# A change to a kernel

A Trainium2 kernel in Tile for eight cores. Each change is traced through the code before it is run; then its result is given, and at the end why.

## The inputs

From the reference program:

~~~python
kernel_name = 'mk_adj_resnorm_d4_adj_256_89f9fb'
~~~

The reference program's inputs, by name, type and shape, before any split over the cores:

~~~text
x: bfloat16 [16, 1024, 256]
adj: bfloat16 [16, 1024, 1024]
L0_gnn_W_q: bfloat16 [256, 256]
L0_gnn_W_k: bfloat16 [256, 256]
L0_gnn_W_v: bfloat16 [256, 256]
L0_gnn_W_e: bfloat16 [8, 1]
L0_gnn_W_o: bfloat16 [256, 256]
L1_gnn_gamma: bfloat16 [256]
L1_gnn_beta: bfloat16 [256]
L1_gnn_W_self: bfloat16 [256, 256]
L1_gnn_W_neigh: bfloat16 [256, 256]
L2_gnn_W_rel: bfloat16 [256, 256]
L2_gnn_b_rel: bfloat16 [256]
L2_gnn_W_root: bfloat16 [256, 256]
L2_gnn_ln_gamma: bfloat16 [256]
L2_gnn_ln_beta: bfloat16 [256]
L3_gnn_eps: bfloat16 [1]
L3_gnn_W1: bfloat16 [256, 512]
L3_gnn_b1: bfloat16 [512]
L3_gnn_W2: bfloat16 [512, 256]
L3_gnn_b2: bfloat16 [256]
~~~

## The kernel

This version passes the check below.

~~~python
from collections import deque
from contextlib import ExitStack
import concourse.bass as bass
from concourse import mybir
from concourse.masks import make_identity
BF = mybir.dt.bfloat16
F32 = mybir.dt.float32
I32 = mybir.dt.int32
ACT = mybir.ActivationFunctionType
ALU = mybir.AluOpType
PSUM = bass.MemoryType.PSUM
BIG = 1e30
EPS = 1e-5
NB, T, D, H, HD = 2, 8, 256, 8, 32
IB = 256
DVE_HEADS = ((3,), (2, 3))
def input_shard_spec():
    ax = ("core_a", "core_b", "hbm")
    return {"x": (ax, None, None), "adj": (ax, None, None)}
def kernel(tc, ins, outs):
    with ExitStack() as es:
        _body(tc, tc.nc, ins, outs, es)
def _body(tc, nc, ins, outs, es):
    nc.scalar.preload_act_table_set("natural_log_exp_and_others")
    const = es.enter_context(tc.tile_pool(name="const", bufs=1))
    sb = es.enter_context(tc.tile_pool(name="sb", bufs=2))
    small = es.enter_context(tc.tile_pool(name="small", bufs=4))
    ps_ = es.enter_context(tc.tile_pool(name="ps", bufs=1, space=PSUM))
    def bank(shape, dt, tag="mm"):
        return ps_.tile(shape, dt, name=tag, tag=tag, bufs={"sc": 5, "mm": 2, "acc": 1}[tag])
    xnat = [const.tile([128, T, D], BF, name=f"x0_{b}") for b in range(NB)]
    nat = {}
    def load_x(b):
        nc.sync.dma_start(out=xnat[b][:], in_=ins["x"][b].rearrange("(p t) f -> p t f", t=T))
    def load_adj(b, c):
        nat[b, c] = sb.tile([128, 2, 1024], BF, name="nat", tag="nat", bufs=3)
        nc.sync.dma_start(out=nat[b, c][:], in_=ins["adj"][b].rearrange("(p t) j -> p t j", t=T)[:, 2 * c : 2 * c + 2, :])
    def load_w(name, kt, cols, eng):
        w = const.tile([128, kt, cols], BF, name="w_" + name)
        eng.dma_start(out=w[:], in_=ins[name].rearrange("(k p) o -> p k o", p=128))
        return w
    load_x(0)
    wk, wq, wv = (load_w("L0_gnn_W_" + c, 2, D, nc.scalar) for c in "kqv")
    load_adj(0, 0)
    we_b = const.tile([128, H], BF, name="we_b")
    nc.gpsimd.dma_start(out=we_b[:], in_=ins["L0_gnn_W_e"].rearrange("h o -> (o h)").partition_broadcast(128))
    ident = const.tile([128, 128], BF, name="ident")
    make_identity(nc, ident[:])
    load_adj(0, 1)
    wo = load_w("L0_gnn_W_o", 2, D, nc.sync)
    load_adj(0, 2)
    load_adj(0, 3)
    ones = const.tile([128, 1], BF, name="ones")
    nc.vector.memset(ones[:], 1.0)
    eps_t = const.tile([128, 1], F32, name="eps_t")
    nc.vector.memset(eps_t[:], EPS)
    vx = [const.tile([128, T, H, HD + 1], BF, name=f"vx{b}") for b in range(NB)]
    for b in range(NB):
        nc.gpsimd.memset(vx[b][:, :, :, HD : HD + 1], 1.0)
    wef = const.tile([128, H], F32, name="wef")
    neg = const.tile([128, H], F32, name="neg")
    sgn = const.tile([128, H], F32, name="sgn")
    negi = const.tile([1, H], I32, name="negi")
    diag = const.tile([128, H, 128], BF, name="diag")
    nc.vector.tensor_copy(out=wef[:], in_=we_b[:])
    nc.vector.tensor_scalar(out=neg[:], in0=wef[:], scalar1=0.0, scalar2=None, op0=ALU.is_lt)
    nc.vector.tensor_copy(out=negi[:], in_=neg[0:1, :])
    nc.vector.tensor_scalar(out=sgn[:], in0=neg[:], scalar1=-2.0, scalar2=1.0, op0=ALU.mult, op1=ALU.add)
    nc.vector.tensor_tensor(out=wef[:], in0=wef[:], in1=sgn[:], op=ALU.mult)
    nc.vector.tensor_scalar(out=wef[:], in0=wef[:], scalar1=1e-20, scalar2=None, op0=ALU.max)
    nc.vector.tensor_tensor(out=wef[:], in0=wef[:], in1=sgn[:], op=ALU.mult)
    wT = {}
    def w_transpose(nm, w, eng):
        ps = bank([128, 2, D], BF, "sc")
        for kt in range(2):
            for ot in range(2):
                nc.tensor.transpose(ps[:, kt, ot * 128 : (ot + 1) * 128], w[:, ot, kt * 128 : (kt + 1) * 128], ident[:])
        wT[nm] = const.tile([128, 2, D], BF, name=f"wT{nm}")
        eng(out=wT[nm][:], in_=ps[:])
    adjT = [const.tile([128, T, 1024], BF, name=f"adjT{b}") for b in range(NB)]
    qT = [const.tile([128, 2, 1024], BF, name=f"qT{b}") for b in range(NB)]
    kT = [const.tile([128, 2, 1024], BF, name=f"kT{b}") for b in range(NB)]
    s_in = [const.tile([128, T], F32, name=f"s_in{b}") for b in range(NB)]
    s_out = [const.tile([128, T], F32, name=f"s_out{b}") for b in range(NB)]
    apn = {}
    xT = [None] * NB
    def cp(e, out, in_):
        (nc.scalar.copy if e == "A" else nc.vector.tensor_copy)(out=out, in_=in_)
    def x_transpose(b, tag, e):
        xT[b] = sb.tile([128, 2, 1024], BF, name="xT", tag="xT", bufs=1)
        for f in range(2):
            ps = bank([128, 1024], BF, tag)
            for t in range(T):
                nc.tensor.transpose(ps[:, t * 128 : (t + 1) * 128], xnat[b][:, t, f * 128 : (f + 1) * 128], ident[:])
            cp(e[f], xT[b][:, f, :], ps[:])
    def proj(b, nm, hg, ih, tag, e):
        dst = (qT if nm == "q" else kT)[b]
        ps = bank([128, 512], F32, tag)
        sl = slice(ih * 512, (ih + 1) * 512)
        for k in range(2):
            nc.tensor.matmul(ps[:], wT[nm][:, k, hg * 128 : (hg + 1) * 128], xT[b][:, k, sl], start=(k == 0), stop=(k == 1))
        if nm == "k":
            cp(e, dst[:, hg, sl], ps[:])
        elif e == "A":
            nc.scalar.mul(out=dst[:, hg, sl], in_=ps[:], mul=HD**-0.5)
        else:
            nc.vector.tensor_scalar(out=dst[:, hg, sl], in0=ps[:], scalar1=HD**-0.5, scalar2=None, op0=ALU.mult)
    def vproj(b, j2, tag, e):
        ps = bank([128, 2, D], F32, tag)
        for u in range(2):
            for k in range(2):
                jt = j2 * 2 + u
                nc.tensor.matmul(ps[:, u, :], xT[b][:, k, jt * 128 : (jt + 1) * 128], wT["v"][:, k, :], start=(k == 0), stop=(k == 1))
        for u in range(2):
            cp(e, vx[b][:, j2 * 2 + u, :, 0:HD], ps[:, u, :].rearrange("p (h d) -> p h d", d=HD))
    def adj_tile(b, c, u, tag, e, pool_an):
        if u == 0:
            apn[b, c] = sb.tile([128, 2, T, IB], BF, name="apn", tag="apn", bufs=2)
        ps = bank([128, T, 128], BF, tag)
        for tj in range(T):
            nc.tensor.transpose(ps[:, tj, :], nat[b, c][:, u, bass.DynSlice(tj, 128, T)], ident[:])
        t = 2 * c + u
        cs = slice(t * 128, (t + 1) * 128)
        us = slice(u * 128, (u + 1) * 128)
        cp(e, adjT[b][:, :, cs], ps[:])
        m = sb.tile([128, T, 128], BF, name="msk", tag="msk", bufs=2)
        nc.vector.tensor_scalar(out=m[:], in0=adjT[b][:, :, cs], scalar1=0.0, scalar2=-BIG, op0=ALU.is_equal, op1=ALU.mult)
        nc.vector.tensor_tensor(out=apn[b, c][:, 0, :, us], in0=adjT[b][:, :, cs], in1=m[:], op=ALU.add)
        (nc.gpsimd if pool_an else nc.vector).tensor_tensor(out=apn[b, c][:, 1, :, us], in0=adjT[b][:, :, cs], in1=m[:], op=ALU.subtract)
    def degrees(b, c):
        ps = bank([128, T + 2], F32, "mm")
        n = 0
        for tj in range(T):
            for u in range(2):
                nc.tensor.matmul(ps[:, tj : tj + 1], nat[b, c][:, u, bass.DynSlice(tj, 128, T)], ones[:], start=(n == 0), stop=False, skip_group_check=True)
                n += 1
        for u in range(2):
            for jt in range(T):
                nc.tensor.matmul(ps[:, T + u : T + u + 1], adjT[b][:, jt, (2 * c + u) * 128 : (2 * c + u + 1) * 128], ones[:], start=False, stop=(n == 31), skip_group_check=True)
                n += 1
        if c == 0:
            nc.vector.tensor_copy(out=s_out[b][:], in_=ps[:, 0:T])
        else:
            nc.vector.tensor_tensor(out=s_out[b][:], in0=ps[:, 0:T], in1=s_out[b][:], op=ALU.add)
        inv_sqrt(s_in[b][:, 2 * c : 2 * c + 2], ps[:, T : T + 2], 1.0, 2)
    def inv_sqrt(dst, src, sg, n):
        z = small.tile([128, n], F32, name="z", tag=f"z{n}")
        nc.vector.tensor_scalar(out=z[:], in0=src, scalar1=0.0, scalar2=None, op0=ALU.is_equal)
        nc.vector.tensor_tensor(out=dst, in0=src, in1=z[:], op=ALU.add)
        nc.scalar.activation(out=dst, in_=dst, func=ACT.Ln)
        nc.scalar.activation(out=dst, in_=dst, func=ACT.Exp, scale=-0.5)
        nc.vector.tensor_scalar(out=z[:], in0=z[:], scalar1=-sg, scalar2=sg, op0=ALU.mult, op1=ALU.add)
        nc.vector.tensor_tensor(out=dst, in0=dst, in1=z[:], op=ALU.mult)
    att = {}
    rs = [const.tile([128, 4, 2, 2, 4], F32, name=f"rs{b}") for b in range(NB)]
    def attention(b):
        pend = deque()
        def av(n):
            while len(pend) > n:
                ib, hg, jp, r, p, acc = pend.popleft()
                for u in range(2):
                    for it in range(2):
                        first = jp == 0 and u == 0 and r == 0 and it == 0
                        last = jp == 3 and u == 1 and r == 3 and it == 1
                        if first:
                            acc.append(bank([128, 2, 4, HD + 1], F32, "acc"))
                        nc.tensor.matmul(acc[0][:, it, r, :], p[:, u, it * 128 : (it + 1) * 128], vx[b][:, jp * 2 + u, hg * 4 + r, :],
                                         start=first, stop=last, skip_group_check=True)
                if jp == 3 and r == 3:
                    w = rs[b][:, ib, hg, :, :]
                    nc.vector.reciprocal(out=w, in_=acc[0][:, :, :, HD])
                    nc.vector.tensor_tensor(out=att[b, ib][:, :, hg * 128 : (hg + 1) * 128].rearrange("p t (h d) -> p t h d", d=HD),
                                            in0=acc[0][:, :, :, 0:HD], in1=w.unsqueeze(3).to_broadcast([128, 2, 4, HD]), op=ALU.mult)
        for ib in range(4):
            isl = slice(ib * IB, (ib + 1) * IB)
            att[b, ib] = sb.tile([128, 2, D], BF, name="att", tag="att", bufs=3)
            for hg in range(2):
                acc = []
                for jp in range(4):
                    j0 = jp * 2
                    lag = len(pend)
                    sc = [None] * 4
                    def bias(r, sel):
                        return apn[b, ib][:, bass.ds(sel[hg * 4 + r], 1), j0 : j0 + 2, :].rearrange("p o j i -> p (o j) i")
                    for r in range(4):
                        sc[r] = bank([128, 2, IB], F32, "sc")
                        if r not in DVE_HEADS[b]:
                            nc.tensor.matmul(sc[r][:], diag[:, hg * 4 + r, :], bias(r, sel_pe), start=True, stop=False, skip_group_check=True)
                        if r < 3:
                            lag -= 1
                            av(max(lag, 2))
                    for u in range(2):
                        for r in range(4):
                            nc.tensor.matmul(sc[r][:, u, :], kT[b][32 * r : 32 * r + 32, hg, (j0 + u) * 128 : (j0 + u + 1) * 128],
                                             qT[b][32 * r : 32 * r + 32, hg, isl], start=(u == 0 and r in DVE_HEADS[b]), stop=(u == 1),
                                             tile_position=(32 * r, 0), skip_group_check=True)
                    av(2)
                    for r in range(4):
                        h = hg * 4 + r
                        if r in DVE_HEADS[b]:
                            nc.vector.scalar_tensor_tensor(out=sc[r][:], in0=bias(r, sel_dve), scalar=wef[:, h : h + 1], in1=sc[r][:], op0=ALU.mult, op1=ALU.add)
                    for r in range(4):
                        p = sb.tile([128, 2, IB], BF, name="P", tag="P", bufs=8)
                        nc.scalar.activation(out=p[:], in_=sc[r][:], func=ACT.Exp)
                        pend.append((ib, hg, jp, r, p, acc))
                    yield
        av(0)
        yield
    def ln(y, xo, xh=None, act=True):
        st = small.tile([128, 2, 6], F32, name="st", tag="st")
        mv = small.tile([128, 2, 2], F32, name="mv", tag="mv")
        rstd = small.tile([128, 2], F32, name="rstd", tag="rstd")
        nmr = small.tile([128, 2], F32, name="nmr", tag="nmr")
        for u in range(2):
            nc.vector.bn_stats(out=st[:, u, :], in_=y[:, u, :])
            nc.vector.bn_aggr(out=mv[:, u, :], in_=st[:, u, :])
        nc.scalar.activation(out=rstd[:], in_=mv[:, :, 1], func=ACT.Ln, bias=eps_t[:])
        nc.scalar.activation(out=rstd[:], in_=rstd[:], func=ACT.Exp, scale=-0.5)
        nc.vector.scalar_tensor_tensor(out=nmr[:], in0=mv[:, :, 0], scalar=-1.0, in1=rstd[:], op0=ALU.mult, op1=ALU.mult)
        for u in range(2):
            if act:
                nc.scalar.activation(out=xo[:, u, :], in_=y[:, u, :], func=ACT.Identity, scale=rstd[:, u : u + 1], bias=nmr[:, u : u + 1])
            else:
                nc.vector.tensor_scalar(out=xo[:, u, :], in0=y[:, u, :], scalar1=rstd[:, u : u + 1], scalar2=nmr[:, u : u + 1], op0=ALU.mult, op1=ALU.add)
        if xh is not None:
            r2 = small.tile([128, 2], F32, name="r2", tag="r2")
            nc.vector.tensor_tensor(out=r2[:], in0=rstd[:], in1=rstd[:], op=ALU.mult)
            nc.vector.tensor_tensor(out=r2[:], in0=r2[:], in1=mv[:, :, 1], op=ALU.mult)
            nc.scalar.activation(out=r2[:], in_=r2[:], func=ACT.Ln, bias=eps_t[:])
            nc.scalar.activation(out=r2[:], in_=r2[:], func=ACT.Exp, scale=-0.5)
            for u in range(2):
                nc.vector.tensor_scalar(out=xh[:, u, :], in0=xo[:, u, :], scalar1=r2[:, u : u + 1], scalar2=None, op0=ALU.mult)
    class Lazy(dict):
        def __init__(self, tag, shape, bufs):
            self.tag, self.shape, self.bufs = tag, shape, bufs
        def __missing__(self, b):
            self[b] = sb.tile(self.shape, BF, name=self.tag, tag=self.tag, bufs=self.bufs)
            return self[b]
    x1 = x2 = x3 = xo4 = Lazy("xs", [128, T, D], 2)
    hT = [Lazy("hT", [128, 2, 1024], 2)] * 2
    us = [Lazy("us", [128, T, D], 3) for _ in range(2)]
    W = {}
    def tsl(c):
        return slice(2 * c, 2 * c + 2)
    def to_T(b, l, c, src, g, be):
        ps = bank([128, 2, 256], BF)
        for f in range(2):
            for u in range(2):
                nc.tensor.transpose(ps[:, f, u * 128 : (u + 1) * 128], src[:, u, f * 128 : (f + 1) * 128], ident[:])
        for f in range(2):
            nc.vector.tensor_scalar(out=hT[l][b][:, f, c * 256 : (c + 1) * 256], in0=ps[:, f, :], scalar1=g[:, f : f + 1], scalar2=be[:, f : f + 1], op0=ALU.mult, op1=ALU.add)
    def post(b, c):
        ps = bank([128, 2, 256], BF)
        for f in range(2):
            for u in range(2):
                nc.tensor.transpose(ps[:, f, u * 128 : (u + 1) * 128], att[b, c][:, u, f * 128 : (f + 1) * 128], ident[:])
        aT = sb.tile([128, 2, 256], BF, name="aT", tag="aT")
        nc.vector.tensor_copy(out=aT[:], in_=ps[:])
        yield
        ps = bank([128, 2, D], F32)
        for u in range(2):
            for k in range(2):
                nc.tensor.matmul(ps[:, u, :], aT[:, k, u * 128 : (u + 1) * 128], wT["o"][:, k, :], start=(k == 0), stop=(k == 1))
        y = sb.tile([128, 2, D], F32, name="y", tag="y", bufs=2)
        nc.vector.tensor_tensor(out=y[:], in0=ps[:], in1=xnat[b][:, tsl(c), :], op=ALU.add)
        xh = sb.tile([128, 2, D], BF, name="xh", tag="xh", bufs=3)
        ln(y, x1[b][:, tsl(c), :], xh)
        yield
        to_T(b, 0, c, xh, W["g1"], W["be1"])
        yield
        ps = bank([128, 2, D], F32)
        for u in range(2):
            for k in range(2):
                t = 2 * c + u
                nc.tensor.matmul(ps[:, u, :], hT[0][b][:, k, t * 128 : (t + 1) * 128], W["wn"][:, k, :], start=(k == 0), stop=(k == 1))
        for u in range(2):
            t = 2 * c + u
            nc.vector.tensor_scalar(out=us[0][b][:, t, :], in0=ps[:, u, :], scalar1=s_in[b][:, t : t + 1], scalar2=None, op0=ALU.mult)
        yield
    def layer1(b):
        inv_sqrt(s_out[b][:], s_out[b][:], -1.0, T)
        for c in range(4):
            w = sb.tile([128, 2, D], F32, name="w", tag="w", bufs=2)
            ps = bank([128, 2, D], F32)
            for u in range(2):
                t = 2 * c + u
                for k in range(2):
                    nc.tensor.matmul(ps[:, u, :], hT[0][b][:, k, t * 128 : (t + 1) * 128], W["wsum"][:, k, :], start=(k == 0), stop=(k == 1))
            nc.scalar.copy(out=w[:], in_=ps[:])
            yield
            ps = bank([128, 2, D], F32)
            for u in range(2):
                t = 2 * c + u
                for jt in range(T):
                    nc.tensor.matmul(ps[:, u, :], adjT[b][:, jt, t * 128 : (t + 1) * 128], us[0][b][:, jt, :], start=(jt == 0), stop=(jt == T - 1))
                yield
            for u in range(2):
                t = 2 * c + u
                nc.vector.scalar_tensor_tensor(out=w[:, u, :], in0=ps[:, u, :], scalar=s_out[b][:, t : t + 1], in1=w[:, u, :], op0=ALU.mult, op1=ALU.add)
            a = sb.tile([128, 2, D], F32, name="a", tag="a", bufs=2)
            nc.scalar.activation(out=a[:], in_=w[:], func=ACT.Abs)
            nc.scalar.activation(out=a[:], in_=a[:], func=ACT.Exp, scale=-1.0)
            nc.scalar.activation(out=a[:], in_=a[:], func=ACT.Ln, bias=1.0)
            nc.vector.scalar_tensor_tensor(out=w[:], in0=w[:], scalar=0.0, in1=x1[b][:, tsl(c), :], op0=ALU.max, op1=ALU.add)
            y = sb.tile([128, 2, D], F32, name="y", tag="y", bufs=2)
            nc.vector.tensor_tensor(out=y[:], in0=w[:], in1=a[:], op=ALU.add)
            xh = sb.tile([128, 2, D], BF, name="xh", tag="xh", bufs=3)
            ln(y, x2[b][:, tsl(c), :], xh)
            yield
            to_T(b, 1, c, xh, W["g2"], W["be2"])
            yield
            ps = bank([128, 2, D], F32)
            for u in range(2):
                t = 2 * c + u
                for k in range(2):
                    nc.tensor.matmul(ps[:, u, :], hT[1][b][:, k, t * 128 : (t + 1) * 128], W["wrel"][:, k, :], start=(k == 0), stop=(k == 1))
            nc.scalar.copy(out=us[1][b][:, tsl(c), :], in_=ps[:])
            yield
    def layer2(b):
        for c in range(4):
            xx = sb.tile([128, 2, D], BF, name="xx", tag="xx", bufs=2)
            nc.gpsimd.tensor_tensor(out=xx[:], in0=x2[b][:, tsl(c), :], in1=x2[b][:, tsl(c), :], op=ALU.add)
            ps = bank([128, 2, D], F32)
            for u in range(2):
                t = 2 * c + u
                nc.tensor.matmul(ps[:, u, :], one_row[:], W["brel"][:], start=True, stop=False)
                for k in range(2):
                    nc.tensor.matmul(ps[:, u, :], hT[1][b][:, k, t * 128 : (t + 1) * 128], W["wroot"][:, k, :], start=False, stop=False)
                for jt in range(T):
                    nc.tensor.matmul(ps[:, u, :], adjT[b][:, jt, t * 128 : (t + 1) * 128], us[1][b][:, jt, :], start=False, stop=(jt == T - 1))
                yield
            y = sb.tile([128, 2, D], F32, name="y", tag="y", bufs=2)
            nc.vector.scalar_tensor_tensor(out=y[:], in0=ps[:], scalar=0.0, in1=xx[:], op0=ALU.max, op1=ALU.add)
            ln(y, x3[b][:, tsl(c), :])
            yield
    def layer3(b):
        h3 = sb.tile([128, 2, 1024], BF, name="h3", tag="xT", bufs=1)
        hid = {}
        def agg(ih, f):
            ps = bank([128, 512], F32)
            for jt in range(T):
                nc.tensor.matmul(ps[:], x3[b][:, jt, f * 128 : (f + 1) * 128], adjT[b][:, jt, ih * 512 : (ih + 1) * 512], start=(jt == 0), stop=False)
            for u in range(4):
                nc.tensor.matmul(ps[:, u * 128 : (u + 1) * 128], x3[b][:, ih * 4 + u, f * 128 : (f + 1) * 128], W["eident"][:], start=False, stop=(u == 3))
            cp("AD"[f], h3[:, f, ih * 512 : (ih + 1) * 512], ps[:])
        def hidden(ih, m):
            if m == 0:
                hid[ih] = sb.tile([128, 4, 512], BF, name="hid", tag="hid", bufs=1)
            isl = slice(ih * 512, (ih + 1) * 512)
            ps = bank([128, 512], F32)
            for k in range(2):
                nc.tensor.matmul(ps[:], W["w1"][:, k, m * 128 : (m + 1) * 128], h3[:, k, isl], start=(k == 0), stop=(k == 1))
            if m % 2 == 0:
                nc.scalar.activation(out=hid[ih][:, m, :], in_=ps[:], func=ACT.Relu, bias=W["b1"][:, m : m + 1])
            else:
                nc.vector.tensor_scalar(out=hid[ih][:, m, :], in0=ps[:], scalar1=W["b1"][:, m : m + 1], scalar2=0.0, op0=ALU.add, op1=ALU.max)
        def final(c):
            xb = sb.tile([128, 2, D], F32, name="xb", tag="xb", bufs=2)
            nc.gpsimd.tensor_tensor(out=xb[:], in0=x3[b][:, tsl(c), :], in1=W["b2"][:].unsqueeze(1).to_broadcast([128, 2, D]), op=ALU.add)
            ps = bank([128, 2, D], F32)
            for u in range(2):
                t = 2 * c + u
                for m in range(4):
                    nc.tensor.matmul(ps[:, u, :], hid[c // 2][:, m, (t % 4) * 128 : (t % 4 + 1) * 128], W["w2"][:, m, :], start=(m == 0), stop=(m == 3))
            y = sb.tile([128, 2, D], F32, name="y", tag="y", bufs=2)
            nc.vector.tensor_tensor(out=y[:], in0=ps[:], in1=xb[:], op=ALU.add)
            ln(y, xo4[b][:, tsl(c), :])
        for args in ((0, 0), (0, 1), (1, 0)):
            agg(*args)
            yield
        for m in range(4):
            hidden(0, m)
            yield
        agg(1, 1)
        yield
        for c in range(2):
            final(c)
            yield
        gather(b, 0)
        for m in range(4):
            hidden(1, m)
            yield
        for c in range(2, 4):
            final(c)
            yield
        gather(b, 1)
        yield
    dst = outs[0].rearrange("(r b) (p t) f -> b p r (t f)", b=NB, t=T)
    def gather(b, hf):
        ev = sb.tile([128, 8, 4 * D], BF, name="ev", tag="ev", bufs=1)
        with tc.collective(replica_groups=[list(range(8))], shared_outs=[ev[:]], sems=1) as cc:
            (recv,) = cc.sems
            n = cc.remote_dma_broadcast_einops(ev[:], xo4[b][:, hf * 4 : hf * 4 + 4, :].rearrange("p t f -> p (t f)"), remote_sem=recv, repeat="R p f -> S p R f")
            cc.wait_inc(recv, n, acquire=[ev[:]])
        for q in range(2):
            nc.sync.dma_start(out=dst[b][:, 4 * q : 4 * q + 4, hf * 4 * D : (hf + 1) * 4 * D], in_=ev[:, 4 * q : 4 * q + 4, :])
    x_transpose(0, "sc", "AD")
    w_transpose("k", wk, nc.scalar.copy)
    w_transpose("q", wq, nc.vector.tensor_copy)
    for hg in range(2):
        proj(0, "q", hg, 0, "sc", "D")
        for ih in range(2):
            proj(0, "k", hg, ih, "sc", "A")
    w_transpose("v", wv, nc.scalar.copy)
    for j2 in range(4):
        vproj(0, j2, "sc", "A")
    for u in range(2):
        adj_tile(0, 0, u, "sc", "A", False)
    for h in range(H):
        nc.vector.tensor_scalar(out=diag[:, h, :], in0=ident[:], scalar1=wef[:, h : h + 1], scalar2=None, op0=ALU.mult)
    sel_pe = [nc.tensor.value_load(negi[0:1, h : h + 1], min_val=0, max_val=1) for h in range(H)]
    dve_h = set(DVE_HEADS[0]) | set(DVE_HEADS[1])
    sel_dve = {h: nc.vector.value_load(negi[0:1, h : h + 1], min_val=0, max_val=1) for h in range(H) if h % 4 in dve_h}
    for hg in range(2):
        proj(0, "q", hg, 1, "sc", "D")
    w_transpose("o", wo, nc.vector.tensor_copy)
    one_row = const.tile([128, 128], BF, name="one_row")
    def load_rest():
        load_x(1)
        W["wn"], W["ws"] = load_w("L1_gnn_W_neigh", 2, D, nc.gpsimd), load_w("L1_gnn_W_self", 2, D, nc.gpsimd)
        def load_vec(name, kt):
            v = const.tile([128, kt], BF, name="v_" + name)
            nc.gpsimd.dma_start(out=v[:], in_=ins[name].rearrange("(k p) -> p k", p=128))
            vf = const.tile([128, kt], F32, name="vf_" + name)
            nc.gpsimd.tensor_copy(out=vf[:], in_=v[:])
            return vf
        W["g1"], W["be1"] = load_vec("L1_gnn_gamma", 2), load_vec("L1_gnn_beta", 2)
        W["wsum"] = const.tile([128, 2, D], BF, name="wsum")
        nc.gpsimd.tensor_tensor(out=W["wsum"][:], in0=W["ws"][:], in1=W["wn"][:], op=ALU.add)
        W["wrel"], W["wroot"] = load_w("L2_gnn_W_rel", 2, D, nc.gpsimd), load_w("L2_gnn_W_root", 2, D, nc.gpsimd)
        W["w1"], W["w2"] = load_w("L3_gnn_W1", 2, 512, nc.gpsimd), load_w("L3_gnn_W2", 4, D, nc.gpsimd)
        W["g2"], W["be2"] = load_vec("L2_gnn_ln_gamma", 2), load_vec("L2_gnn_ln_beta", 2)
        W["b1"] = load_vec("L3_gnn_b1", 4)
        W["b2"] = const.tile([128, D], BF, name="b2")
        nc.gpsimd.dma_start(out=W["b2"][:], in_=ins["L3_gnn_b2"][:].partition_broadcast(128))
        W["brel"] = const.tile([128, D], BF, name="brel")
        nc.gpsimd.memset(W["brel"][:], 0.0)
        nc.gpsimd.dma_start(out=W["brel"][0:1, :], in_=ins["L2_gnn_b_rel"][:].unsqueeze(0))
        nc.gpsimd.memset(one_row[:], 0.0)
        nc.gpsimd.memset(one_row[0:1, :], 1.0)
        epsb = const.tile([128, 1], BF, name="epsb")
        nc.gpsimd.dma_start(out=epsb[:], in_=ins["L3_gnn_eps"][:].partition_broadcast(128))
        eps1 = const.tile([128, 1], F32, name="eps1")
        nc.gpsimd.tensor_scalar(out=eps1[:], in0=epsb[:], scalar1=1.0, scalar2=None, op0=ALU.add)
        W["eident"] = const.tile([128, 128], BF, name="eident")
        nc.gpsimd.tensor_scalar(out=W["eident"][:], in0=ident[:], scalar1=eps1[:], scalar2=None, op0=ALU.mult)
    def call(fn, *a):
        fn(*a)
        yield
    def seq(*gens):
        for g in gens:
            yield from g
    def prep_chunk(b, c):
        for u in range(2):
            yield from call(adj_tile, b, c, u, "mm", "D", True)
        yield from call(degrees, b, c)
        if b == 0:
            load_adj(1, c)
    def prep_x1():
        yield from call(x_transpose, 1, "mm", "DD")
        for nm in "kq":
            for hg in range(2):
                for ih in range(2):
                    yield from call(proj, 1, nm, hg, ih, "mm", "D")
        for j2 in range(4):
            yield from call(vproj, 1, j2, "mm", "D")
    queue = deque()
    def background(n):
        while n > 0 and queue:
            try:
                next(queue[0])
                n -= 1
            except StopIteration:
                queue.popleft()
    def run(att_gen, steps, per):
        acc = 0.0
        for _ in range(steps):
            next(att_gen, None)
            acc += per
            background(int(acc))
            acc -= int(acc)
    load_rest()
    a0, a1 = attention(0), attention(1)
    queue.extend([call(degrees, 0, 0), call(load_adj, 1, 0), prep_chunk(0, 1)])
    run(a0, 8, 0.8)
    background(100)
    queue.extend([prep_chunk(0, 2), prep_x1()])
    run(a0, 2, 1.25)
    queue.appendleft(post(0, 0))
    run(a0, 6, 1.25)
    queue.appendleft(prep_chunk(0, 3))
    run(a0, 2, 2.0)
    queue.appendleft(post(0, 1))
    queue.append(prep_chunk(1, 0))
    run(a0, 8, 2.0)
    queue.appendleft(post(0, 2))
    run(a0, 7, 2.0)
    background(100)
    queue.extend([post(0, 3), prep_chunk(1, 1), layer1(0)])
    run(a1, 8, 2.2)
    queue.appendleft(prep_chunk(1, 2))
    run(a1, 2, 2.2)
    queue.appendleft(post(1, 0))
    queue.extend([layer2(0), layer3(0)])
    run(a1, 6, 2.2)
    queue.appendleft(prep_chunk(1, 3))
    run(a1, 2, 2.2)
    queue.appendleft(post(1, 1))
    run(a1, 8, 2.2)
    queue.appendleft(post(1, 2))
    run(a1, 7, 2.2)
    for _ in seq(post(1, 3), layer1(1), layer2(1), layer3(1)):
        background(1)
    background(1000)
~~~

## The check

Each version is built for the chip and then run in the instruction-level simulator with its race detector on. The run must end, and the outputs must be finite and agree with the reference within bounds. A version can fail by a data race, a semaphore race, a deadlock, NaN or inf, wrong values, a read of memory that it has not written, or a refusal by the build. The simulator fills memory that was never written with NaN and refuses most reads of bytes that still belong to an earlier tile. Tile gives a tile its slot at its first write; tiles of one tag take their slots in the order in which the code first writes them, while other ready work may be reordered; a deadlock over slots is found when the kernel is built.

## Change 1, to the kernel above

~~~diff
--- before.py
+++ after.py
@@ -13,7 +13,7 @@
 EPS = 1e-5
 NB, T, D, H, HD = 2, 8, 256, 8, 32
 IB = 256
-DVE_HEADS = ((3,), (2, 3))
+DVE_HEADS = ((), (3,))
 def input_shard_spec():
     ax = ("core_a", "core_b", "hbm")
     return {"x": (ax, None, None), "adj": (ax, None, None)}
@@ -35,43 +35,55 @@
     def load_adj(b, c):
         nat[b, c] = sb.tile([128, 2, 1024], BF, name="nat", tag="nat", bufs=3)
         nc.sync.dma_start(out=nat[b, c][:], in_=ins["adj"][b].rearrange("(p t) j -> p t j", t=T)[:, 2 * c : 2 * c + 2, :])
-    def load_w(name, kt, cols, eng):
-        w = const.tile([128, kt, cols], BF, name="w_" + name)
+    def load_w(name, kt, cols, eng, temp=False):
+        w = sb.tile([128, kt, cols], BF, name="P", tag="P", bufs=8) if temp else const.tile([128, kt, cols], BF, name="w_" + name)
         eng.dma_start(out=w[:], in_=ins[name].rearrange("(k p) o -> p k o", p=128))
         return w
     load_x(0)
-    wk, wq, wv = (load_w("L0_gnn_W_" + c, 2, D, nc.scalar) for c in "kqv")
+    we_b = const.tile([128, H], BF, name="we_b")
+    nc.scalar.dma_start(out=we_b[:], in_=ins["L0_gnn_W_e"].rearrange("h o -> (o h)").partition_broadcast(128))
+    wk, wq = (load_w("L0_gnn_W_" + c, 2, D, nc.scalar, True) for c in "kq")
     load_adj(0, 0)
-    we_b = const.tile([128, H], BF, name="we_b")
-    nc.gpsimd.dma_start(out=we_b[:], in_=ins["L0_gnn_W_e"].rearrange("h o -> (o h)").partition_broadcast(128))
+    wv = load_w("L0_gnn_W_v", 2, D, nc.scalar, True)
+    load_adj(0, 1)
+    wo = load_w("L0_gnn_W_o", 2, D, nc.sync, True)
+    load_adj(0, 2)
+    warm = sb.tile([128, 512], BF, name="P", tag="P", bufs=8)
+    nc.gpsimd.memset(warm[:], 0.0)
     ident = const.tile([128, 128], BF, name="ident")
     make_identity(nc, ident[:])
-    load_adj(0, 1)
-    wo = load_w("L0_gnn_W_o", 2, D, nc.sync)
-    load_adj(0, 2)
-    load_adj(0, 3)
-    ones = const.tile([128, 1], BF, name="ones")
-    nc.vector.memset(ones[:], 1.0)
+    pow2 = const.tile([128, H], F32, name="pow2")
+    for h in range(H):
+        nc.gpsimd.memset(pow2[:, h : h + 1], float(1 << h))
     eps_t = const.tile([128, 1], F32, name="eps_t")
-    nc.vector.memset(eps_t[:], EPS)
+    nc.gpsimd.memset(eps_t[:], EPS)
     vx = [const.tile([128, T, H, HD + 1], BF, name=f"vx{b}") for b in range(NB)]
     for b in range(NB):
         nc.gpsimd.memset(vx[b][:, :, :, HD : HD + 1], 1.0)
     wef = const.tile([128, H], F32, name="wef")
     neg = const.tile([128, H], F32, name="neg")
     sgn = const.tile([128, H], F32, name="sgn")
-    negi = const.tile([1, H], I32, name="negi")
+    mask = const.tile([128, 1], F32, name="mask")
+    maski = const.tile([128, 1], I32, name="maski")
     diag = const.tile([128, H, 128], BF, name="diag")
-    nc.vector.tensor_copy(out=wef[:], in_=we_b[:])
-    nc.vector.tensor_scalar(out=neg[:], in0=wef[:], scalar1=0.0, scalar2=None, op0=ALU.is_lt)
-    nc.vector.tensor_copy(out=negi[:], in_=neg[0:1, :])
-    nc.vector.tensor_scalar(out=sgn[:], in0=neg[:], scalar1=-2.0, scalar2=1.0, op0=ALU.mult, op1=ALU.add)
-    nc.vector.tensor_tensor(out=wef[:], in0=wef[:], in1=sgn[:], op=ALU.mult)
-    nc.vector.tensor_scalar(out=wef[:], in0=wef[:], scalar1=1e-20, scalar2=None, op0=ALU.max)
-    nc.vector.tensor_tensor(out=wef[:], in0=wef[:], in1=sgn[:], op=ALU.mult)
+    def edge_weights():
+        nc.vector.tensor_copy(out=wef[:], in_=we_b[:])
+        nc.vector.tensor_scalar(out=neg[:], in0=wef[:], scalar1=0.0, scalar2=None, op0=ALU.is_lt)
+        nc.vector.tensor_scalar(out=sgn[:], in0=neg[:], scalar1=-2.0, scalar2=1.0, op0=ALU.mult, op1=ALU.add)
+        nc.vector.tensor_tensor(out=neg[:], in0=neg[:], in1=pow2[:], op=ALU.mult)
+        nc.vector.reduce_sum(out=mask[:], in_=neg[:], axis=mybir.AxisListType.X)
+        nc.vector.tensor_copy(out=maski[:], in_=mask[:])
+        nc.vector.tensor_tensor(out=wef[:], in0=wef[:], in1=sgn[:], op=ALU.mult)
+        nc.vector.tensor_scalar(out=wef[:], in0=wef[:], scalar1=1e-20, scalar2=None, op0=ALU.max)
+        nc.vector.tensor_tensor(out=wef[:], in0=wef[:], in1=sgn[:], op=ALU.mult)
+        for h in range(H):
+            nc.vector.tensor_scalar(out=diag[:, h, :], in0=ident[:], scalar1=wef[:, h : h + 1], scalar2=None, op0=ALU.mult)
+    def signs(eng, heads):
+        v = eng.value_load(maski[0:1, 0:1], min_val=0, max_val=255)
+        return {h: eng.snap((v >> h) & 1, min_val=0, max_val=1) for h in heads}
     wT = {}
-    def w_transpose(nm, w, eng):
-        ps = bank([128, 2, D], BF, "sc")
+    def w_transpose(nm, w, eng, tag="sc"):
+        ps = bank([128, 2, D], BF, tag)
         for kt in range(2):
             for ot in range(2):
                 nc.tensor.transpose(ps[:, kt, ot * 128 : (ot + 1) * 128], w[:, ot, kt * 128 : (kt + 1) * 128], ident[:])
@@ -111,38 +123,39 @@
             for k in range(2):
                 jt = j2 * 2 + u
                 nc.tensor.matmul(ps[:, u, :], xT[b][:, k, jt * 128 : (jt + 1) * 128], wT["v"][:, k, :], start=(k == 0), stop=(k == 1))
-        for u in range(2):
-            cp(e, vx[b][:, j2 * 2 + u, :, 0:HD], ps[:, u, :].rearrange("p (h d) -> p h d", d=HD))
-    def adj_tile(b, c, u, tag, e, pool_an):
-        if u == 0:
-            apn[b, c] = sb.tile([128, 2, T, IB], BF, name="apn", tag="apn", bufs=2)
+        cp(e, vx[b][:, j2 * 2 : j2 * 2 + 2, :, 0:HD], ps[:].rearrange("p u (h d) -> p u h d", d=HD))
+    def adj_T(b, c, u, tag, e):
         ps = bank([128, T, 128], BF, tag)
         for tj in range(T):
             nc.tensor.transpose(ps[:, tj, :], nat[b, c][:, u, bass.DynSlice(tj, 128, T)], ident[:])
         t = 2 * c + u
-        cs = slice(t * 128, (t + 1) * 128)
+        cp(e, adjT[b][:, :, t * 128 : (t + 1) * 128], ps[:])
+    def adj_mask(b, c, u, pool_an):
+        if u == 0:
+            apn[b, c] = sb.tile([128, 2, T, IB], BF, name="apn", tag="apn", bufs=2)
+        src = adjT[b][:, :, (2 * c + u) * 128 : (2 * c + u + 1) * 128]
         us = slice(u * 128, (u + 1) * 128)
-        cp(e, adjT[b][:, :, cs], ps[:])
         m = sb.tile([128, T, 128], BF, name="msk", tag="msk", bufs=2)
-        nc.vector.tensor_scalar(out=m[:], in0=adjT[b][:, :, cs], scalar1=0.0, scalar2=-BIG, op0=ALU.is_equal, op1=ALU.mult)
-        nc.vector.tensor_tensor(out=apn[b, c][:, 0, :, us], in0=adjT[b][:, :, cs], in1=m[:], op=ALU.add)
-        (nc.gpsimd if pool_an else nc.vector).tensor_tensor(out=apn[b, c][:, 1, :, us], in0=adjT[b][:, :, cs], in1=m[:], op=ALU.subtract)
+        nc.vector.tensor_scalar(out=m[:], in0=src, scalar1=0.0, scalar2=-BIG, op0=ALU.is_equal, op1=ALU.mult)
+        nc.vector.tensor_tensor(out=apn[b, c][:, 0, :, us], in0=src, in1=m[:], op=ALU.add)
+        (nc.gpsimd if pool_an else nc.vector).tensor_tensor(out=apn[b, c][:, 1, :, us], in0=src, in1=m[:], op=ALU.subtract)
+    def pool_sum(dst, src, n, length):
+        t = sb.tile([128, 1024], F32, name="tree", tag="tree", bufs=1)
+        v = t[:, 0 : n * length // 2].rearrange("p (n l) -> p n l", n=n)
+        half = length // 2
+        nc.gpsimd.tensor_tensor(out=v, in0=src[:, :, 0:half], in1=src[:, :, half:length], op=ALU.add)
+        while half > 2:
+            half //= 2
+            nc.gpsimd.tensor_tensor(out=v[:, :, 0:half], in0=v[:, :, 0:half], in1=v[:, :, half : 2 * half], op=ALU.add)
+        nc.gpsimd.tensor_tensor(out=dst, in0=v[:, :, 0], in1=v[:, :, 1], op=ALU.add)
     def degrees(b, c):
-        ps = bank([128, T + 2], F32, "mm")
-        n = 0
-        for tj in range(T):
-            for u in range(2):
-                nc.tensor.matmul(ps[:, tj : tj + 1], nat[b, c][:, u, bass.DynSlice(tj, 128, T)], ones[:], start=(n == 0), stop=False, skip_group_check=True)
-                n += 1
-        for u in range(2):
-            for jt in range(T):
-                nc.tensor.matmul(ps[:, T + u : T + u + 1], adjT[b][:, jt, (2 * c + u) * 128 : (2 * c + u + 1) * 128], ones[:], start=False, stop=(n == 31), skip_group_check=True)
-                n += 1
-        if c == 0:
-            nc.vector.tensor_copy(out=s_out[b][:], in_=ps[:, 0:T])
-        else:
-            nc.vector.tensor_tensor(out=s_out[b][:], in0=ps[:, 0:T], in1=s_out[b][:], op=ALU.add)
-        inv_sqrt(s_in[b][:, 2 * c : 2 * c + 2], ps[:, T : T + 2], 1.0, 2)
+        z2 = small.tile([128, 2], F32, name="dg2", tag="dg2")
+        pool_sum(z2[:], nat[b, c][:], 2, 1024)
+        inv_sqrt(s_in[b][:, 2 * c : 2 * c + 2], z2[:], 1.0, 2)
+        z = small.tile([128, T], F32, name="dg", tag="dg")
+        pool_sum((s_out[b] if c == 0 else z)[:], adjT[b][:, :, c * 256 : (c + 1) * 256], T, 256)
+        if c:
+            nc.gpsimd.tensor_tensor(out=s_out[b][:], in0=z[:], in1=s_out[b][:], op=ALU.add)
     def inv_sqrt(dst, src, sg, n):
         z = small.tile([128, n], F32, name="z", tag=f"z{n}")
         nc.vector.tensor_scalar(out=z[:], in0=src, scalar1=0.0, scalar2=None, op0=ALU.is_equal)
@@ -206,7 +219,7 @@
                     yield
         av(0)
         yield
-    def ln(y, xo, xh=None, act=True):
+    def ln(y, xo, xh=None, act=False):
         st = small.tile([128, 2, 6], F32, name="st", tag="st")
         mv = small.tile([128, 2, 2], F32, name="mv", tag="mv")
         rstd = small.tile([128, 2], F32, name="rstd", tag="rstd")
@@ -394,26 +407,36 @@
             cc.wait_inc(recv, n, acquire=[ev[:]])
         for q in range(2):
             nc.sync.dma_start(out=dst[b][:, 4 * q : 4 * q + 4, hf * 4 * D : (hf + 1) * 4 * D], in_=ev[:, 4 * q : 4 * q + 4, :])
-    x_transpose(0, "sc", "AD")
-    w_transpose("k", wk, nc.scalar.copy)
-    w_transpose("q", wq, nc.vector.tensor_copy)
-    for hg in range(2):
-        proj(0, "q", hg, 0, "sc", "D")
-        for ih in range(2):
-            proj(0, "k", hg, ih, "sc", "A")
-    w_transpose("v", wv, nc.scalar.copy)
-    for j2 in range(4):
-        vproj(0, j2, "sc", "A")
-    for u in range(2):
-        adj_tile(0, 0, u, "sc", "A", False)
-    for h in range(H):
-        nc.vector.tensor_scalar(out=diag[:, h, :], in0=ident[:], scalar1=wef[:, h : h + 1], scalar2=None, op0=ALU.mult)
-    sel_pe = [nc.tensor.value_load(negi[0:1, h : h + 1], min_val=0, max_val=1) for h in range(H)]
+    with tc.manual_schedule(engines={mybir.EngineType.PE, mybir.EngineType.Activation, mybir.EngineType.DVE}):
+        for _ in range(11):
+            ps = bank([128, 512], F32, "mm")
+            nc.tensor.matmul(ps[:], warm[:, 0:128], warm[:], start=True, stop=True)
+        edge_weights()
+        x_transpose(0, "sc", "DA")
+        w_transpose("k", wk, nc.scalar.copy)
+        w_transpose("q", wq, nc.vector.tensor_copy)
+        proj(0, "k", 0, 0, "sc", "A")
+        proj(0, "q", 0, 0, "sc", "D")
+        adj_T(0, 0, 0, "sc", "A")
+        adj_mask(0, 0, 0, False)
+        adj_T(0, 0, 1, "sc", "A")
+        adj_mask(0, 0, 1, False)
+        proj(0, "k", 0, 1, "sc", "A")
+        w_transpose("v", wv, nc.scalar.copy)
+        sel_pe = signs(nc.tensor, range(H))
+        vproj(0, 0, "mm", "A")
+        vproj(0, 1, "mm", "A")
+        proj(0, "q", 1, 0, "mm", "D")
+        proj(0, "k", 1, 0, "mm", "A")
+        vproj(0, 2, "mm", "A")
+        vproj(0, 3, "mm", "D")
+        proj(0, "k", 1, 1, "mm", "D")
+        w_transpose("o", wo, nc.scalar.copy, "mm")
     dve_h = set(DVE_HEADS[0]) | set(DVE_HEADS[1])
-    sel_dve = {h: nc.vector.value_load(negi[0:1, h : h + 1], min_val=0, max_val=1) for h in range(H) if h % 4 in dve_h}
-    for hg in range(2):
-        proj(0, "q", hg, 1, "sc", "D")
-    w_transpose("o", wo, nc.vector.tensor_copy)
+    sel_dve = signs(nc.vector, [h for h in range(H) if h % 4 in dve_h])
+    def rest0():
+        yield from call(proj, 0, "q", 0, 1, "mm", "D")
+        yield from call(proj, 0, "q", 1, 1, "mm", "D")
     one_row = const.tile([128, 128], BF, name="one_row")
     def load_rest():
         load_x(1)
@@ -452,7 +475,8 @@
             yield from g
     def prep_chunk(b, c):
         for u in range(2):
-            yield from call(adj_tile, b, c, u, "mm", "D", True)
+            yield from call(adj_T, b, c, u, "mm", "D")
+            adj_mask(b, c, u, True)
         yield from call(degrees, b, c)
         if b == 0:
             load_adj(1, c)
@@ -481,8 +505,8 @@
             acc -= int(acc)
     load_rest()
     a0, a1 = attention(0), attention(1)
-    queue.extend([call(degrees, 0, 0), call(load_adj, 1, 0), prep_chunk(0, 1)])
-    run(a0, 8, 0.8)
+    queue.extend([call(load_adj, 0, 3), prep_chunk(0, 1), rest0(), call(degrees, 0, 0), call(load_adj, 1, 0)])
+    run(a0, 8, 1.1)
     background(100)
     queue.extend([prep_chunk(0, 2), prep_x1()])
     run(a0, 2, 1.25)
~~~

### Trace

1. The diff, hunk by hunk.
   - `DVE_HEADS` becomes `((), (3,))`.
   - `wk, wq, wv, wo` and a new `warm` move to tag "P" (8 bufs). `we_b` moves to the scalar queue, and the early `load_adj(0, 3)` goes.
   - `ones` and `negi` go; `pow2`, `mask`, `maski` come, with `edge_weights` and `signs`.
   - `vproj` evacuates in one copy. `adj_tile` splits into `adj_T` and `adj_mask`.
   - `degrees` moves from PE and PSUM to `pool_sum` on GpSimd, with tags "tree", "dg" and "dg2".
   - `ln` defaults to `act=False`.
   - The prologue sits in `manual_schedule` for PE, ACT and DVE; two q projections move to `rest0`.
   - `prep_chunk` calls the two halves, and the first queue list is reordered.

2. `DVE_HEADS`. For b=0 no r is in the empty tuple, so each of the four banks gets its diag matmul with `start=True`, then score matmuls with `start=False`. For b=1, r=3 alone takes `start=(u == 0 ...)`, and the u=1 matmul writes other columns whose bits that start cleared. `dve_h` is {3}, so `sel_dve` holds 3 and 7, which are the only keys `hg * 4 + r` asks for. This closes.

3. Tag "P". `wk`, `wq`, `wv` and `wo` are 2·256·2 = 1024 bytes, and so is `warm` (512·2). They occupy five of eight slots. Attention's P tiles follow in code, and the weights' last readers are the `w_transpose` calls ahead of them. No later P tile is needed to release an early one, so no slot cycle arises.

4. Signs. `sgn` is computed from `neg` before `neg` is multiplied by `pow2`. `pow2` columns 0..7 are written as 1, 2, ... 128 by the memsets. The sum is at most 255 and exact in fp32. `maski` is written on all partitions and read at `[0:1, 0:1]`; `(v >> h) & 1` yields bit h. Does every bias selection have a key? `range(H)` gives 0..7. Nothing is unwritten here.

5. `vproj` copy. `ps` viewed as p u h d is [128,2,8,32], and the output slice of `vx` has the same shape. The source is PSUM, and the engine is ACT or DVE, both of which may read it. All four j2 values 0..3 run, so t = 0..7 is covered.

6. Manual block. Eleven warm matmuls rotate over the two "mm" banks with no reader. After that each "sc" or "mm" bank waits at most for a copy or a warm matmul that is earlier in code: the sixth "sc" bank (`proj q`) needs one of the first five to be free, for example the first x_transpose bank, copied by DVE. The three engines follow code order, and GpSimd and the DMA queues supply only inputs that do not depend on the block. No cycle appears. `proj(0,"q",hg,1)` is in `rest0`, drained by `background(100)` after step 8, ahead of ib=2 which reads columns 512 up.

7. Slots of "nat". Code order of first writes is now (0,0), (0,1), (0,2), (0,3), (1,1), (1,0), (1,2), (1,3). (0,3) needs a release by `degrees(0,0)` or `degrees(0,1)`, neither of which reads a later nat tile. (1,0) needs (0,2), released by `prep_chunk(0,2)`, which also does not need (1,0). `prep_chunk(1,0)` comes after its load. Is there a deadlock? None is shown.

8. Space, in bytes per partition, since the total is close. Const comes to about 84224 (adjT 32768, qT and kT 16384, xnat 8192, vx 8448, the rest smaller). Tag pool `sb` with tree 4096 comes to 124928 (ev 16384, apn 16384, nat 12288, us 12288 and the rest). `small` comes to about 1280. The sum is 210432 against about 208 KiB, so it fits. The Trainium skill's SBUF page gives about 208 KiB as usable.

9. `pool_sum`. For `z2`, n=2 and length=1024: v is [128,2,512], then half runs 256, ... 2, and the last add takes columns 0 and 1. For `dg`, n=8 and length=256: v is [128,8,128]. Both use 1024 fp32 of `tree`. All operands are SBUF, legal on GpSimd, which may not touch PSUM according to the Trainium skill's PSUM page. The sums themselves are right.

10. Who writes `s_out[b]` first? The writing lines are `pool_sum((s_out[b] if c == 0 else z)[:], ...)` and, `if c:`, `nc.gpsimd.tensor_tensor(out=s_out[b][:], in0=z[:], in1=s_out[b][:], op=ALU.add)`. So only c=0 initialises; c≥1 reads first.
    The old queue was `call(degrees, 0, 0), call(load_adj, 1, 0), prep_chunk(0, 1)`, with c=0 ahead of c=1. The new one is `call(load_adj, 0, 3), prep_chunk(0, 1), rest0(), call(degrees, 0, 0), call(load_adj, 1, 0)`.
    `background` serves `queue[0]` until it is exhausted. Tick 1 is the load; tick 2 is `adj_T(0,1,0)`; tick 3 is `adj_mask` u=0 and `adj_T` u=1; tick 4 is `adj_mask` u=1 and `degrees(0,1)`. Ticks 5 and 6 are the rest0 projections, and tick 7 is `degrees(0,0)`.

11. Does anything write `s_out[0]` before tick 4? It is declared by `const.tile` with no memset, and its only other writer is `inv_sqrt` in `layer1`, much later. The code therefore emits the c=1 add with `in1=s_out[0]` ahead of any write; Tile's dependency tracking then keeps the c=0 write behind that access. The add reads bytes that nobody wrote.
    Were the read tolerated, the add would put NaN in `s_out[0]`, and `degrees(0,0)` at tick 7 would overwrite it, losing chunk 1's column sums. Chunks 2 and 3 add normally, so finite wrong degrees would follow.

12. Batch 1. `prep_chunk(1,0)` is drained by `background(100)` before `prep_chunk(1,1)` is queued, so c=0 comes first there. The apn rotation: the first `adj_mask(1,0)` falls on the sixteenth tick of the eight-step run, at step 25, after ib=2 ended at step 23. `ln` with `act=False` uses the DVE branch already present, with [128,1] fp32 scalars. These close.

13. Weighing. The unwritten read of `s_out[0]` by `degrees(0,1)` is certain on every schedule, since the code order fixes it, and it comes before any wrong output. The lost chunk-1 sum (wrong values) is its later consequence. No race, cycle or overflow of space was found. The forecast is a failure through a read of never written memory.

Verdict before the run: it reads memory that it has not written, or goes out of bounds (chance of passing: 4 in 100).

### Result

The version read memory that it had not written, or went out of bounds.

~~~text
concourse.bass_interp.WorkerFailure: Worker process crashed during simulation: 1 (exit code 1), 2 (exit code 1), 3 (exit code 1), 4 (exit code 1), 5 (exit code 1), 6 (exit code 1), 7 (exit code 1), 8 (exit code 1)
Worker 1 raised RuntimeError: Attempt to read data for sbuf tensor s_out0_162 (id: 36) accessed memory that's uninitialized
(The other workers' errors are in this exception's `raised`, and on stderr.)
~~~

## Trying a fix

Steps 10 and 11 found this fault. The message's `s_out0_162` is `s_out[0]`, tile name `s_out0`; `degrees(0, 1)` reads it as `in1` before the reordered queue reaches `degrees(0, 0)`. The other `degrees` calls already keep c=0 first, so only that queue line needs mending.

~~~diff
--- before.py
+++ after.py
@@ -506,5 +506,5 @@
     load_rest()
     a0, a1 = attention(0), attention(1)
-    queue.extend([call(load_adj, 0, 3), prep_chunk(0, 1), rest0(), call(degrees, 0, 0), call(load_adj, 1, 0)])
+    queue.extend([call(load_adj, 0, 3), call(degrees, 0, 0), prep_chunk(0, 1), rest0(), call(load_adj, 1, 0)])
     run(a0, 8, 1.1)
     background(100)
~~~

`degrees(0, 0)` now writes all of `s_out[0]` before chunks 1, 2 and 3 add to it, so no sum is lost. Tiles and space stay the same. `background(100)` still drains the list before ib=1, and the load of (0,3) waits only for a release that `degrees(0, 0)` gives without needing it. The remaining risk is a later fault that the crash hid, in the sign selection, slots or batch 1; none was found in recounting. Chance of passing: 87 in 100.

The patched version passed the check.

The run confirms that the queue order was the whole fault for this check; the patched version was not run on a chip. The patch cures it and gives up only the late place of `degrees(0, 0)`. `degrees` itself, which assigns or adds by `c`, was another place to mend. The forecast's "`background(100)` still drains the list" is false: `run(a0, 8, 1.1)` gives eight ticks, which emit all the work before ib=1.

## Why change 1 failed

The deciding rule, no read before a write, is the checker's, seen in the message; the order is in the code. What protected these lines before the change was that `call(degrees, 0, 0)` stood ahead of `prep_chunk(0, 1)`. A chip would be harmed: by the code, `degrees(0, 0)` would overwrite chunk 1's contribution whatever the bytes held, giving wrong degrees (not run).

The trace in hindsight. Steps 10 and 11 decided it, and they hold.

Step 12's "at step 25, after ib=2 ended at step 23" holds with steps counted from zero. Attention yields once per jp, eight per ib; counted from one, as in step 6's "after step 8", ib=2 covers steps 17 to 24, the eight-step run covers steps 19 to 26, and its sixteenth tick falls in step 26. The order is the same either way.

Step 12 is false where it says that `prep_chunk(1,0)` is "drained by `background(100)`". Its last tick, `degrees(1, 0)`, follows the four ticks of `post(0, 2)` in `run(a0, 7, 2.0)`, which gives fourteen, so the queue is empty before that `background(100)`. It is still emitted before `prep_chunk(1, 1)` is queued, so the conclusion stands.

Step 6 is false where it says that `rest0` is "drained by `background(100)` after step 8". `run(a0, 8, 1.1)` gives eight ticks, one per step, and the two projections are emitted on ticks 5 and 6, as step 10 says. In the patched version they move to ticks 6 and 7. They are still ahead of ib=2, so the conclusion stands.

Step 8's "about 84224" and 124928 were given with only their larger addends; a recount from the code, with each tile rounded up to 32 bytes, gives 84224, 124928 and 1280. The build did reach simulation, which settles that space and slots were no refusal. The overwrite that would lose chunk 1's sums, the second fault named, is absent from the patched version, where `degrees(0, 0)` is emitted first.

To carry over. When queued work is reordered and one item initialises an accumulator by assignment while the others add to it, trace the queue to see which item is emitted first.
